# A change to a kernel

A Trainium2 kernel in Tile. Each change is traced through the code before it is run; then its result is given, and at the end why.

## The inputs

From the reference program:

~~~python
kernel_name = 'mk_perceiver_d4_seqx_r4_52ba4f'
~~~

The reference program's inputs, by name, type and shape:

~~~text
x: float32 [16, 64, 256]
ctx_1024: float32 [16, 1601, 256]
mask_BxSxS2_bk1: bool [16, 64, 1601]
mask_1xSxS2_ff0: float32 [1, 64, 1601]
L0_attn_wq: float32 [256, 64]
L0_attn_bq: float32 [64]
L0_attn_wqc: float32 [64, 128]
L0_attn_bqc: float32 [128]
L0_attn_wqr: float32 [256, 128]
L0_attn_bqr: float32 [128]
L0_attn_wkv: float32 [256, 64]
L0_attn_bkv: float32 [64]
L0_attn_wkr: float32 [256, 128]
L0_attn_bkr: float32 [128]
L0_attn_wkc: float32 [64, 128]
L0_attn_bkc: float32 [128]
L0_attn_wv: float32 [64, 256]
L0_attn_bv: float32 [256]
L0_attn_wo: float32 [256, 256]
L0_attn_bo: float32 [256]
L0_ffn_Wg: float32 [8, 256]
L0_ffn_W1: float32 [8, 682, 256]
L0_ffn_W2: float32 [8, 682, 256]
L0_ffn_W3: float32 [8, 256, 682]
L1_xattn_Wq: float32 [256, 512]
L1_xattn_Wk: float32 [256, 512]
L1_xattn_Wv: float32 [256, 512]
L1_xattn_Wo: float32 [512, 256]
L1_xattn_bo: float32 [256]
L1_attn_w_qkv: float32 [768, 256]
L1_attn_b_qkv: float32 [768]
L1_attn_w_out: float32 [256, 256]
L1_attn_b_out: float32 [256]
L1_ffn_w1: float32 [1024, 256]
L1_ffn_conv_w: float32 [1024, 1, 3]
L1_ffn_conv_b: float32 [1024]
L1_ffn_w2: float32 [256, 1024]
L2_xattn_kernel_q: float32 [1, 1, 256, 256]
L2_xattn_kernel_k: float32 [1, 1, 256, 256]
L2_xattn_kernel_v: float32 [1, 1, 256, 256]
L2_xattn_bias_q: float32 [256]
L2_xattn_bias_k: float32 [256]
L2_xattn_bias_v: float32 [256]
L2_attn_Wq: float32 [256, 256]
L2_attn_Wk: float32 [256, 256]
L2_attn_Wv: float32 [256, 256]
L2_attn_Wfc: float32 [256, 256]
L2_attn_bfc: float32 [256]
L2_attn_gamma: float32 [256]
L2_attn_beta: float32 [256]
L2_ffn_wg_red: float32 [16, 256]
L2_ffn_wg: float32 [8, 16]
L2_ffn_w1: float32 [8, 256, 1024]
L2_ffn_b1: float32 [8, 1024]
L2_ffn_w2: float32 [8, 1024, 256]
L2_ffn_b2: float32 [8, 256]
L3_attn_cpe1_w: float32 [256, 1, 3]
L3_attn_cpe1_b: float32 [256]
L3_attn_norm1_g: float32 [256]
L3_attn_norm1_b: float32 [256]
L3_attn_in_w: float32 [256, 256]
L3_attn_in_b: float32 [256]
L3_attn_actp_w: float32 [256, 256]
L3_attn_actp_b: float32 [256]
L3_attn_dwc_w: float32 [256, 1, 3]
L3_attn_dwc_b: float32 [256]
L3_attn_qk_w: float32 [256, 512]
L3_attn_qk_b: float32 [512]
L3_attn_lepe_w: float32 [256, 1, 3]
L3_attn_lepe_b: float32 [256]
L3_attn_out_w: float32 [256, 256]
L3_attn_out_b: float32 [256]
L3_attn_cpe2_w: float32 [256, 1, 3]
L3_attn_cpe2_b: float32 [256]
L3_attn_norm2_g: float32 [256]
L3_attn_norm2_b: float32 [256]
L3_attn_fc1_w: float32 [256, 1024]
L3_attn_fc1_b: float32 [1024]
L3_attn_fc2_w: float32 [1024, 256]
L3_attn_fc2_b: float32 [256]
L3_ffn_router_w: float32 [8, 256]
L3_ffn_w1: float32 [8, 256, 1024]
L3_ffn_w2: float32 [8, 1024, 256]
~~~

## The kernel

This version passes the check below. Parts that the changes do not touch are left out, as marked.

~~~python
import math
import numpy as np
import concourse.bass as bass
import concourse.tile as tile
from concourse import mybir
F32 = mybir.dt.float32
U8 = mybir.dt.uint8
AF = mybir.ActivationFunctionType
ALU = mybir.AluOpType
AX = mybir.AxisListType
PSUM = bass.MemoryType.PSUM
P = 128
B, S, D = 16, 64, 256
NT = B * S // P
NTOK = B * S
S2 = 1601
NKT = 13
HALVES = ((0, 1024), (1024, S2 - 1024))
HID0 = 682
NC0 = 6
E = 8
CAP = max(1, int(1.25 * NTOK / E * 2))
BIG = 3.0e38
MAGIC = 12582912.0
def _key_rows(kt):
    return min(P, S2 - kt * P)
def _hid0_rows(c):
    return min(P, HID0 - c * P)
def _constants():
    p = np.arange(P)
    cols, at = [], {}
    def put(name, a):
        a = np.asarray(a, np.float64).reshape(P, -1)
        n = sum(c.shape[1] for c in cols)
        at[name] = (n, a.shape[1])
        cols.append(a)
    same = (p[:, None] // S) == (p[None, :] // S)
# ... lines 38 to 66 left out
_PVEC = [
# ... lines 68 to 76 left out
_BVEC = [
# ... lines 78 to 83 left out
    def t(name, *axes):
        return np.ascontiguousarray(a[name].transpose(axes))
# ... lines 86 to 128 left out
class Net:
    def __init__(self, tc, io):
        self.tc, self.nc, self.io = tc, tc.nc, io
        self.flip = 0
        self.fixed = False
    def evac(self, out, in_):
        self.flip ^= 1
        if self.flip:
            self.nc.scalar.copy(out, in_)
        else:
            self.nc.vector.tensor_copy(out, in_)
    def pinned(self, ins):
        if self.fixed:
            self.tc.keep_in_program_order(ins)
    def mm(self, out, lhsT, rhs, start=True, stop=True):
        self.pinned(self.nc.tensor.matmul(out, lhsT, rhs, start=start, stop=stop))
    def tr(self, out, in_):
        n = in_.shape[0]
        self.pinned(self.nc.tensor.transpose(out, in_, self.ident[:n, :n]))
    def psum(self, pool, shape, tag):
        return pool.tile(shape, F32, tag=tag, name=tag)
    def c(self, name):
        o, n = self.cat[name]
        return self.cst[:, o : o + n]
    def pv(self, name):
        o, n = self.pat[name]
        return self.pvec[:, o : o + n]
    def bv(self, i):
        return self.bvec[:, i * D : (i + 1) * D]
    def load_constants(self, pool):
        nc, io = self.nc, self.io
        self.x = pool.tile([P, NT, D], F32, tag="x", name="x")
        nc.sync.dma_start(self.x, io["x"].rearrange("(t p) d -> p t d", p=P))
        self.cat = _constants()[1]
        self.cst = pool.tile([P, io["cst"].shape[1]], F32, tag="cst", name="cst")
# ... lines 164 to 168 left out
        self.pvec = pool.tile([P, o], F32, tag="pvec", name="pvec")
        nc.scalar.dma_start(self.pvec, io["pvec"])
        self.bvec = pool.tile([P, len(_BVEC) * D], F32, tag="bvec", name="bvec")
        nc.scalar.dma_start(self.bvec, io["bvec"].partition_broadcast(P))
        self.gates = pool.tile([P, 2, 2 * E + 16], F32, tag="gates", name="gates")
# ... lines 174 to 177 left out
        self.b2 = pool.tile([E, D], F32, tag="b2", name="b2")
        nc.scalar.dma_start(self.b2, io["L2_ffn_b2"])
        self.wg2 = pool.tile([E, 16], F32, tag="wg2", name="wg2")
        nc.scalar.dma_start(self.wg2, io["L2_ffn_wg"])
        self.ident = self.c("ident")
    def slot(self, pool, tag, parts):
        n_cols = {"wst": 4096, "stream": 6530}[tag]
        t = pool.tile([P, n_cols], F32, tag=tag, name=tag)
# ... lines 186 to 201 left out
    def load_ctx(self, b):
        cT, cn = self.slot(self.stream, "stream", (self.io["ctxT"][b], self.io["ctx"][b]))
        return cn, cT
    def weights(self, *names):
        return self.slot(self.wpool, "wst", [self.io[n] for n in names])
    def layernorm(self, small, src, out, eps=1e-5):
        nc = self.nc
        for h in range(2):
            mv = small.tile([P, 4, 2], F32, tag="mv", name="mv")
            for i in range(4):
                st = small.tile([P, 6], F32, tag="bst", name="bst")
                nc.vector.bn_stats(st, src[:, 4 * h + i, :])
                nc.vector.bn_aggr(mv[:, i, :], st)
            ve = small.tile([P, 4], F32, tag="ve", name="ve")
            nc.vector.tensor_scalar(ve, mv[:, :, 1], eps, None, ALU.add)
            rs = small.tile([P, 4], F32, tag="rs", name="rs")
# ... lines 218 to 223 left out
    def to_T(self, pp, tag, src, dst, g=None, b=None):
        for h in range(2):
            for kc in range(2):
                ps = self.psum(pp, [P, 512], tag)
                for i in range(4):
                    self.tr(ps[:, i * P : (i + 1) * P], src[:, 4 * h + i, kc * P : (kc + 1) * P])
                o = dst[:, kc, h * 512 : (h + 1) * 512]
                if g is None:
                    self.evac(o, ps)
                else:
                    self.nc.vector.tensor_scalar(
                        o, ps, g[:, kc : kc + 1], b[:, kc : kc + 1], ALU.mult, ALU.add
                    )
    def to_N(self, pp, tag, srcT, dst):
        for t in range(0, NT, 2):
            ps = self.psum(pp, [P, 2, D], tag)
            for i in range(2):
                for kc in range(2):
                    self.tr(
                        ps[:, i, kc * P : (kc + 1) * P], srcT[:, kc, (t + i) * P : (t + i + 1) * P]
                    )
            self.evac(dst[:, t : t + 2, :], ps)
    def norm_T(self, wk, small, pp, tag):
        xn = wk.tile([P, NT, D], F32, tag="xn", name="xn")
        self.layernorm(small, self.x, xn)
        xnT = wk.tile([P, 2, NTOK], F32, tag="xnT", name="xnT")
        self.to_T(pp, tag, xn, xnT)
        return xn, xnT
    def add_bias(self, i):
        for t in range(NT):
            self.nc.gpsimd.tensor_tensor(self.x[:, t, :], self.x[:, t, :], self.bv(i), ALU.add)
    def add_to_x(self, t, ap):
        self.nc.vector.tensor_tensor(self.x[:, t, :], ap, self.x[:, t, :], ALU.add)
    def project_T(self, ps, w, xT, cols, tok):
        n = w.shape[1]
        for kc in range(n):
            self.mm(ps, w[:, kc, cols], xT[:, kc, tok], kc == 0, kc == n - 1)
    def project_N(self, ps, xT, t, w, cols=slice(None)):
        n = w.shape[1]
        for kc in range(n):
            self.mm(ps, xT[:, kc, t * P : (t + 1) * P], w[:, kc, cols], kc == 0, kc == n - 1)
    def probs_T(self, sp, pst, Sx, bias, scale, total):
        nc = self.nc
        nc.scalar.activation(Sx, Sx, AF.Exp, bias=bias, scale=scale, accum_out=total)
        PT = sp.tile([P, NKT, P], F32, tag="PT", name="PT")
        for g in range(0, NKT, 4):
            ps = self.psum(pst, [P, 512], "pst")
            n = min(4, NKT - g)
            for i in range(n):
                kn = _key_rows(g + i)
                self.tr(ps[:kn, i * P : (i + 1) * P], Sx[:, (g + i) * P : (g + i) * P + kn])
            kn = _key_rows(g)
            self.evac(
                PT[:kn, g : g + n, :], ps[:kn, : n * P].rearrange("p (k q) -> p k q", q=P)
            )
        return PT
    def L0_xattn(self, _):
        nc, tc = self.nc, self.tc
        with (
            tc.tile_pool(name="l0x", bufs=1) as wk,
            tc.tile_pool(name="l0xm", bufs=4) as small,
        ):
            Q2 = wk.tile([P, 2, B, 2, S], F32, tag="Q2", name="Q2")
            with (
                tc.tile_pool(name="l0xn", bufs=1) as wn,
                tc.tile_pool(name="l0xn_t", bufs=4, space=PSUM) as pst,
# ... lines 290 to 297 left out
            with (
                tc.tile_pool(name="l0xs", bufs=2) as sp,
                tc.tile_pool(name="l0x_s", bufs=2, space=PSUM) as pss,
                tc.tile_pool(name="l0x_t", bufs=3, space=PSUM) as pst,
                tc.tile_pool(name="l0x_a", bufs=1, space=PSUM) as psa,
            ):
                self.fixed = True
                self.cur = {}
                pairs = {}
                def prepare(b, kc):
                    if kc == 0:
                        cn, cT = self.load_ctx(b)
                        m8 = sp.tile([P, S2], U8, tag="m8", name="m8", bufs=1)
                        nc.sync.dma_start(m8[0:S], self.io["mask0"][b])
                        nc.sync.dma_start(m8[S:P], self.io["mask0"][b])
                        mneg = sp.tile([P, S2], F32, tag="mneg", name="mneg")
                        nc.gpsimd.tensor_scalar(mneg, m8, -10000.0, 1.0, ALU.mult, ALU.mult)
                        tot = small.tile([P, 8], F32, tag="tot", name="tot")
                        self.cur = dict(b=b, cn=cn, cT=cT, mneg=mneg, tot=tot)
                    return dict(self.cur, kc=kc, Sx={}, mx={})
                def scores(st, jj, h):
                    b, kc = st["b"], st["kc"]
                    o, n = HALVES[h]
                    two = (2 * jj, 2 * jj + 1)
                    ps = {j: self.psum(pss, [P, 1024], "pss") for j in two}
                    for c0 in range(0, n, 512):
                        w = min(512, n - c0)
                        for j in two:
                            r = slice(j * 32, j * 32 + 32)
                            self.mm(
                                ps[j][:, c0 : c0 + w],
                                Q2[r, kc, b, :, :].rearrange("p j s -> p (j s)"),
                                st["cT"][r, kc, o + c0 : o + c0 + w],
                            )
                    for j in two:
                        if h == 0:
                            st["Sx"][j] = sp.tile([P, S2], F32, tag="Sx", name="Sx", bufs=8)
                            st["mx"][j] = small.tile([P, 2], F32, tag="mx", name="mx")
                        Sx, mx = st["Sx"][j], st["mx"][j]
                        nc.vector.tensor_tensor_reduce(
                            out=Sx[:, o : o + n], in0=ps[j][:, :n], in1=st["mneg"][:, o : o + n],
                            op0=ALU.add, op1=ALU.max, scale=1.0, scalar=-BIG,
                            accum_out=mx[:, h : h + 1],
                        )
                        if h == 1:
                            nm = small.tile([P, 1], F32, tag="nm", name="nm")
                            nc.vector.tensor_reduce(nm, mx, AX.X, ALU.max, negate=True)
                            k = kc * 4 + j
                            nc.scalar.activation(
                                Sx, Sx, AF.Exp, bias=nm, scale=1.0,
                                accum_out=st["tot"][:, k : k + 1],
                            )
                def turn(st, g):
                    n = min(4, NKT - g)
                    kn = _key_rows(g)
                    st["PT"] = {}
                    for j in range(4):
                        ps = self.psum(pst, [P, 4, P], "pst")
                        for i in range(n):
                            o = (g + i) * P
                            self.tr(ps[:kn, i, :], st["Sx"][j][:, o : o + kn])
                        PT = sp.tile([P, 4, P], F32, tag="PT", name="PT", bufs=7)
                        self.evac(PT[:kn, :n, :], ps[:kn, :n, :])
                        st["PT"][j] = PT
                def values(st, g, PT):
                    if g == 0:
                        st["acc"] = self.psum(psa, [P, P], "acc")
                    n = min(4, NKT - g)
                    kn = _key_rows(g)
                    for i in range(n):
                        for j in range(4):
                            f = st["kc"] * P + j * 32
                            self.mm(
                                st["acc"][j * 32 : (j + 1) * 32, :],
                                st["cn"][:kn, g + i, f : f + 32], PT[j][:kn, i, :],
                                g + i == 0, g + i == NKT - 1,
                            )
                def finish(st):
                    b, kc, acc = st["b"], st["kc"], st["acc"]
                    t, bo = b // 2, (b % 2) * S
                    if b % 2 == 0 and kc == 0:
                        pairs[t] = (
                            sp.tile([P, 2, P], F32, tag="attT", name="attT"),
                            small.tile([P, 8, 2], F32, tag="rec", name="rec"),
                        )
                    aT, rec = pairs[t]
                    o = aT[:, kc, bo : bo + S]
                    par = self.c("par")
                    nc.vector.tensor_scalar(o, acc[:, 0:S], par[:, 0:1], None, ALU.mult)
                    nc.vector.scalar_tensor_tensor(
                        o, acc[:, S:P], par[:, 1:2], o, ALU.mult, ALU.add
                    )
                    if kc:
                        for i in range(2):
                            nc.vector.reciprocal(
                                rec[bo : bo + S, :, i], st["tot"][i * S : (i + 1) * S, :]
                            )
                def back(t):
                    aT, rec = pairs[t]
                    ps = self.psum(pst, [P, 16, 16], "pst")
                    flat = ps.rearrange("p h d -> p (h d)")
                    for c in range(2):
                        self.tr(flat[:, c * P : (c + 1) * P], aT[:, c, :])
                    att = sp.tile([P, 16, 16], F32, tag="att", name="att", bufs=1)
                    nc.vector.tensor_tensor(
                        att, ps,
                        rec.rearrange("p a j -> p (a j)").unsqueeze(2).to_broadcast([P, 16, 16]),
                        ALU.mult,
                    )
                    nc.gpsimd.tensor_tensor(
                        self.x[:, t, :], self.x[:, t, :], att.rearrange("p h d -> p (h d)"),
                        ALU.add,
                    )
                last, late, due = None, None, None
                for u in [(b, kc) for b in range(B) for kc in range(2)] + [None, None]:
                    st = prepare(*u) if u is not None else None
                    for i in range(4):
                        if st is not None:
                            scores(st, i // 2, i % 2)
                        if last is not None:
                            PT = last.get("PT")
                            turn(last, 4 * i)
                            if i:
                                values(last, 4 * (i - 1), PT)
                        if i == 0 and late is not None:
                            values(late, 12, late["PT"])
                            finish(late)
                            if late["b"] % 2 and late["kc"]:
                                due = late["b"] // 2
                        if i == 2 and due is not None:
                            back(due)
                            due = None
                    late, last = last, st
                self.fixed = False
    def load_L1_xattn(self):
        return self.weights("L1_xattn_Wq", "L1_WkT", "L1_xattn_Wv", "L1_xattn_Wo")
    def L1_xattn(self, w):
        nc, tc = self.nc, self.tc
        Wq, WkT, Wv, Wo = w
        HD = 64
        G = 4
        with (
            tc.tile_pool(name="l1x", bufs=1) as wk,
            tc.tile_pool(name="l1xm", bufs=4) as small,
            tc.tile_pool(name="l1x_t", bufs=2, space=PSUM) as pst,
        ):
            qT = wk.tile([P, 4, NTOK], F32, tag="qT", name="qT")
            with tc.tile_pool(name="l1xn", bufs=1) as wn:
                _, xnT = self.norm_T(wn, small, pst, "pst")
                self.add_bias(2)
                for c in range(4):
                    for h in range(2):
                        ps = self.psum(pst, [P, 512], "pst")
                        tok = slice(h * 512, (h + 1) * 512)
                        self.project_T(ps, Wq, xnT, slice(c * P, (c + 1) * P), tok)
                        self.evac(qT[:, c, tok], ps)
            with (
                tc.tile_pool(name="l1xs", bufs=2) as sp,
                tc.tile_pool(name="l1x_s", bufs=2, space=PSUM) as pss,
                tc.tile_pool(name="l1x_a", bufs=2, space=PSUM) as psa,
            ):
                for b in range(B):
                    if b % G == 0:
                        qk = sp.tile([P, 2, G, 8, S], F32, tag="qk", name="qk")
                        tok = slice(b * S, (b + G) * S)
                        for h in range(8):
                            r = (h % 2) * HD
                            ps = self.psum(pst, [P, 2, G * S], "pst")
                            for c in range(2):
# ... lines 467 to 469 left out
                                )
                            self.evac(
                                qk[:, :, :, h, :], ps.rearrange("p c (g s) -> p c g s", s=S)
                            )
                    cn, cT = self.load_ctx(b)
                    bo = (b % 2) * S
                    if b % 2 == 0:
                        oT = sp.tile([P, 4, P], F32, tag="oT", name="oT")
                    for j in range(4):
                        q = qk[:, :, b % G, 2 * j : 2 * j + 2, :].rearrange("p c h s -> p c (h s)")
                        Sx = sp.tile([P, S2], F32, tag="Sx", name="Sx")
                        mx = small.tile([P, 2], F32, tag="mx", name="mx")
                        for h, (o, n) in enumerate(HALVES):
                            ps = self.psum(pss, [P, 1024], "pss")
                            for c0 in range(0, n, 512):
                                wd = min(512, n - c0)
                                for c in range(2):
                                    self.mm(
# ... lines 488 to 490 left out
                            nc.vector.tensor_scalar(
                                Sx[:, o : o + n], ps[:, :n], HD**-0.5, None, ALU.mult, ALU.max,
                                accum_out=mx[:, h : h + 1],
                            )
                        nm = small.tile([P, 1], F32, tag="nm", name="nm")
                        nc.vector.tensor_reduce(nm, mx, AX.X, ALU.max, negate=True)
                        tot = small.tile([P, 1], F32, tag="tot", name="tot")
                        PT = self.probs_T(sp, pst, Sx, nm, 1.0, tot)
                        acc = self.psum(psa, [P, D], "acc")
                        for kt in range(NKT):
                            kn = _key_rows(kt)
                            self.mm(acc, PT[:kn, kt, :], cn[:kn, kt, :], kt == 0, kt == NKT - 1)
                        rec = small.tile([P, 1], F32, tag="rec", name="rec")
                        nc.vector.reciprocal(rec, tot)
                        Z = sp.tile([P, D], F32, tag="Z", name="Z")
                        nc.vector.tensor_scalar(Z, acc, rec, None, ALU.mult)
                        ps = self.psum(pst, [P, 2, P], "pst")
                        for c in range(2):
                            self.tr(ps[:, c, :], Z[:, c * P : (c + 1) * P])
                        ZT = sp.tile([P, 2, P], F32, tag="ZT", name="ZT")
                        self.evac(ZT, ps)
                        po = self.psum(pst, [P, S], "pst")
                        for i in range(2):
                            r = i * HD
                            for c in range(2):
# ... lines 516 to 519 left out
                                )
                        self.evac(oT[:, j, bo : bo + S], po)
                    if b % 2:
                        py = self.psum(pst, [P, D], "pst")
# ... lines 524 to 526 left out
    def load_L2_xattn(self):
        return self.weights("L2_kq", "L2_kk", "L2_kv", "mask1T")
    def L2_xattn(self, w):
# ... lines 530 to 532 left out
        with (
            tc.tile_pool(name="l2x", bufs=1) as wk,
            tc.tile_pool(name="l2xs", bufs=2) as sp,
            tc.tile_pool(name="l2xm", bufs=4) as small,
            tc.tile_pool(name="l2x_k", bufs=2, space=PSUM) as psk,
            tc.tile_pool(name="l2x_t", bufs=2, space=PSUM) as pst,
            tc.tile_pool(name="l2x_o", bufs=2, space=PSUM) as pso,
        ):
            _, xnT = self.norm_T(wk, small, pst, "pst")
            qT = wk.tile([P, 2, NTOK], F32, tag="qT", name="qT")
            for c in range(2):
                for h in range(2):
                    ps = self.psum(pst, [P, 512], "pst")
                    tok = slice(h * 512, (h + 1) * 512)
                    self.project_T(ps, Kq, xnT, slice(c * P, (c + 1) * P), tok)
                    nc.scalar.activation(qT[:, c, tok], ps, AF.Relu, bias=bq[:, c : c + 1])
            nc.vector.tensor_scalar(qT, qT, D**-0.5, None, ALU.mult)
            for b in range(B):
                cn, cT = self.load_ctx(b)
                kT = sp.tile([P, 2, S2], F32, tag="kT", name="kT")
# ... lines 553 to 564 left out
                v = sp.tile([P, NKT, D], F32, tag="v", name="v")
# ... lines 566 to 577 left out
                L = sp.tile([P, NKT, S], F32, tag="L", name="L")
# ... lines 579 to 602 left out
    def L3_xattn(self, _):
        nc, tc = self.nc, self.tc
        with (
            tc.tile_pool(name="l3x", bufs=1) as wk,
            tc.tile_pool(name="l3xs", bufs=2) as sp,
            tc.tile_pool(name="l3xm", bufs=4) as small,
        ):
            xnT = wk.tile([P, 2, NTOK], F32, tag="xnT", name="xnT")
            with (
                tc.tile_pool(name="l3xn", bufs=1) as wn,
                tc.tile_pool(name="l3xn_t", bufs=4, space=PSUM) as pst,
            ):
                xn = wn.tile([P, NT, D], F32, tag="xn", name="xn")
                self.layernorm(small, self.x, xn)
                self.to_T(pst, "pst", xn, xnT)
            with (
                tc.tile_pool(name="l3x_s", bufs=7, space=PSUM) as pss,
                tc.tile_pool(name="l3x_a", bufs=1, space=PSUM) as psa,
            ):
                self.fixed = True
                ctx, attT = {}, {}
                def prepare(b, kc):
                    if kc == 0:
                        ctx[b] = self.load_ctx(b)
                    q8 = sp.tile([P, 8, S], F32, tag="q8", name="q8")
                    nc.gpsimd.tensor_tensor(
                        q8,
                        xnT[:, kc, b * S : (b + 1) * S].unsqueeze(1).to_broadcast([P, 8, S]),
                        self.c("hm8").unsqueeze(2).to_broadcast([P, 8, S]),
                        ALU.mult,
                    )
                    Pr = sp.tile([P, NKT, 4, P], F32, tag="Pr", name="Pr")
                    return dict(b=b, kc=kc, q8=q8, Pr=Pr, cn=ctx[b][0], cT=ctx[b][1])
                def scores(st, g):
                    n = min(4, NKT - g)
                    kn = _key_rows(g)
                    ps = [self.psum(pss, [P, 4, P], "pss") for _ in range(4)]
                    for i in range(n):
                        keys = slice((g + i) * P, (g + i) * P + kn)
                        for j in range(4):
                            r = slice(j * 32, j * 32 + 32)
                            self.mm(
                                ps[j][:kn, i, :], st["cT"][r, st["kc"], keys],
                                st["q8"][r, 2 * j : 2 * j + 2, :].rearrange("p h s -> p (h s)"),
                            )
                    for j in range(4):
                        nc.scalar.activation(
                            st["Pr"][:kn, g : g + n, j, :], ps[j][:kn, :n, :], AF.Silu
                        )
                def values(st, g):
                    if g == 0:
                        st["acc"] = self.psum(psa, [P, P], "acc")
                    n = min(4, NKT - g)
                    kn = _key_rows(g)
                    for kt in range(g, g + n):
                        for j in range(4):
                            f = st["kc"] * P + j * 32
                            self.mm(
                                st["acc"][j * 32 : (j + 1) * 32, :], st["cn"][:kn, kt, f : f + 32],
                                st["Pr"][:kn, kt, j, :], kt == 0, kt == NKT - 1,
                            )
                def finish(st):
                    b, kc, acc = st["b"], st["kc"], st["acc"]
                    if b % 2 == 0 and kc == 0:
                        attT[b // 2] = sp.tile([P, 2, P], F32, tag="attT", name="attT")
                    aT = attT[b // 2]
                    o = aT[:, kc, (b % 2) * S : (b % 2 + 1) * S]
                    par = self.c("par")
                    nc.vector.tensor_scalar(o, acc[:, 0:S], par[:, 0:1], None, ALU.mult)
                    nc.vector.scalar_tensor_tensor(
                        o, acc[:, S:P], par[:, 1:2], o, ALU.mult, ALU.add
                    )
                def back(t):
                    ps = self.psum(psa, [P, 2, P], "acc")
                    for c in range(2):
                        self.tr(ps[:, c, :], attT[t][:, c, :])
                    self.add_to_x(t, ps.rearrange("p c d -> p (c d)"))
# ... lines 680 to 697 left out
    def out_proj(self, wk, pst, att, Wo, t):
        ps = self.psum(pst, [P, 2, P], "pst")
        for kc in range(2):
            self.tr(ps[:, kc, :], att[:, kc * P : (kc + 1) * P])
        aT = wk.tile([P, 2, P], F32, tag="aT", name="aT", bufs=2)
        self.evac(aT, ps)
        py = self.psum(pst, [P, D], "pst")
        for kc in range(2):
            self.mm(py, aT[:, kc, :], Wo[:, kc, :], kc == 0, kc == 1)
        self.add_to_x(t, py)
    def load_L0_attn(self):
        return self.weights(
            "L0_attn_wq", "L0_attn_wkv", "L0_attn_wqc", "L0_attn_wkc", "L0_attn_wqr", "L0_attn_wkr",
            "L0_attn_wv", "L0_attn_wo",
        )
    def L0_attn(self, w):
        nc, tc = self.nc, self.tc
        wq, wkv, wqc, wkc, wqr, wkr, wv, wo = w
        H = 16
        with (
            tc.tile_pool(name="l0a", bufs=1) as wk,
            tc.tile_pool(name="l0as", bufs=2) as sp,
            tc.tile_pool(name="l0am", bufs=4) as small,
            tc.tile_pool(name="l0a_t", bufs=4, space=PSUM) as pst,
            tc.tile_pool(name="l0a_a", bufs=2, space=PSUM) as psa,
        ):
            _, xnT = self.norm_T(wk, small, pst, "pst")
            self.add_bias(1)
            qT = wk.tile([P, 2, NTOK], F32, tag="qT", name="qT")
            kT = wk.tile([P, 2, NTOK], F32, tag="kT", name="kT")
            for dst, w1, b1, w2, b2, wr, br in (
                (qT, wq, "bq", wqc, "bqc", wqr, "bqr"), (kT, wkv, "bkv", wkc, "bkc", wkr, "bkr"),
            ):
                b1, b2, br = (self.pv(f"L0_attn_{n}") for n in (b1, b2, br))
                cl = wk.tile([64, NTOK], F32, tag="cl", name="cl", bufs=2)
                for h in range(2):
# ... lines 734 to 742 left out
                    r = sp.tile([P, 8, S], F32, tag="r", name="r")
                    r2 = r.rearrange("p b s -> p (b s)")
                    nc.vector.tensor_scalar(r2, ps, br, None, ALU.add)
                    sw = sp.tile([P, 8, S], F32, tag="sw", name="sw")
# ... lines 747 to 755 left out
            v = wk.tile([P, NT, D], F32, tag="v", name="v")
# ... lines 757 to 760 left out
            for t in range(NT):
                tok = slice(t * P, (t + 1) * P)
                Sx = sp.tile([P, H, P], F32, tag="Sx", name="Sx")
                for kc in range(2):
                    k8 = sp.tile([P, 8, P], F32, tag="k8", name="k8")
# ... lines 766 to 777 left out
                mx = small.tile([P, H], F32, tag="mx", name="mx")
# ... lines 779 to 783 left out
                tot = small.tile([P, H], F32, tag="tot", name="tot")
                nc.vector.tensor_reduce(tot, Sx, AX.X, ALU.add)
                rec = small.tile([P, H], F32, tag="rec", name="rec")
                nc.vector.reciprocal(rec, tot)
                acc = self.psum(psa, [P, H, 16], "acc")
                for g in range(0, H, 4):
# ... lines 790 to 792 left out
                    PT = sp.tile([P, 4, P], F32, tag="PT", name="PT")
# ... lines 794 to 797 left out
                att = sp.tile([P, H, 16], F32, tag="att", name="att")
# ... lines 799 to 802 left out
    def elu1_T(self, sp, out, ps, bias, shape):
        nc = self.nc
        e = sp.tile(shape, F32, tag="elu_e", name="elu_e")
        nc.vector.tensor_scalar(e, ps, bias, 0.0, ALU.add, ALU.min)
        nc.scalar.activation(e, e, AF.Exp)
        nc.vector.tensor_scalar(out, ps, bias, 0.0, ALU.add, ALU.max)
        nc.gpsimd.tensor_tensor(out, out, e, ALU.add)
    def load_L1_attn(self):
        return self.weights("L1_wqkvT", "L1_woutT")
    def L1_attn(self, w):
        nc, tc = self.nc, self.tc
        wqkv, wout = w
        H = 16
        bqkv = self.pv("L1_attn_b_qkv")
        with (
            tc.tile_pool(name="l1a", bufs=1) as wk,
            tc.tile_pool(name="l1as", bufs=2) as sp,
            tc.tile_pool(name="l1am", bufs=4) as small,
            tc.tile_pool(name="l1a_t", bufs=4, space=PSUM) as pst,
            tc.tile_pool(name="l1a_a", bufs=2, space=PSUM) as psa,
        ):
            _, xnT = self.norm_T(wk, small, pst, "pst")
            self.add_bias(4)
            qkT = wk.tile([P, 4, NTOK], F32, tag="qkT", name="qkT")
# ... lines 827 to 832 left out
            v = wk.tile([P, NT, H, 17], F32, tag="v", name="v")
# ... lines 834 to 840 left out
            for t in range(NT):
                tok = slice(t * P, (t + 1) * P)
                acc = self.psum(psa, [P, H, 17], "acc")
                for kc in range(2):
                    q8 = sp.tile([P, 8, P], F32, tag="q8", name="q8")
# ... lines 846 to 849 left out
                    for g in range(2):
                        ps = self.psum(pst, [P, 4, P], "pst")
                        self.mm(ps, qkT[:, 2 + kc, tok], q8[:, 4 * g : 4 * g + 4, :])
                        AT = sp.tile([P, 4, P], F32, tag="AT", name="AT")
# ... lines 854 to 859 left out
                den = small.tile([P, H], F32, tag="den", name="den")
                nc.vector.tensor_scalar(den, acc[:, :, 16], 1e-6, None, ALU.add)
                nc.vector.reciprocal(den, den)
                att = sp.tile([P, H, 16], F32, tag="att", name="att")
# ... lines 864 to 867 left out
    def load_L2_attn(self):
        return self.weights("L2_attn_Wq", "L2_attn_Wk", "L2_attn_Wv", "L2_attn_Wfc")
    def L2_attn(self, w):
        nc, tc = self.nc, self.tc
        Wq, Wk, Wv, Wfc = w
        with (
            tc.tile_pool(name="l2a", bufs=1) as wk,
            tc.tile_pool(name="l2as", bufs=2) as sp,
            tc.tile_pool(name="l2am", bufs=4) as small,
            tc.tile_pool(name="l2a_t", bufs=4, space=PSUM) as pst,
        ):
            _, xnT = self.norm_T(wk, small, pst, "pst")
            self.add_bias(6)
            qT = wk.tile([P, 2, NTOK], F32, tag="qT", name="qT")
            kT = wk.tile([P, 2, NTOK], F32, tag="kT", name="kT")
# ... lines 883 to 889 left out
            out = wk.tile([P, NT, D], F32, tag="out", name="out")
            for t in range(NT):
                tok = slice(t * P, (t + 1) * P)
                v = sp.tile([P, D], F32, tag="v", name="v")
# ... lines 894 to 899 left out
                Sx = sp.tile([P, P], F32, tag="Sx", name="Sx")
# ... lines 901 to 903 left out
                nm = small.tile([P, 1], F32, tag="nm", name="nm")
                nc.vector.tensor_reduce(nm, Sx, AX.X, ALU.max, negate=True)
                tot = small.tile([P, 1], F32, tag="tot", name="tot")
                nc.scalar.activation(Sx, Sx, AF.Exp, bias=nm, scale=1.0, accum_out=tot)
                rec = small.tile([P, 1], F32, tag="rec", name="rec")
# ... lines 909 to 911 left out
                PT = sp.tile([P, P], F32, tag="PT", name="PT")
# ... lines 913 to 917 left out
            oT = wk.tile([P, 2, NTOK], F32, tag="oT", name="oT")
# ... lines 919 to 923 left out
    def first_max(self, small, lg, tag):
        nc = self.nc
        shape = [P, NT, E]
        m = small.tile([P, NT, 1], F32, tag=f"m{tag}", name=f"m{tag}")
        nc.vector.tensor_reduce(m, lg, AX.X, ALU.max)
        oh = small.tile(shape, F32, tag=f"oh{tag}", name=f"oh{tag}")
# ... lines 930 to 933 left out
        lo = small.tile([P, NT, 1], F32, tag=f"lo{tag}", name=f"lo{tag}")
# ... lines 935 to 937 left out
    def top2(self, small, lg):
# ... lines 939 to 941 left out
        lg2 = small.tile(shape, F32, tag="lg2", name="lg2")
        nc.vector.scalar_tensor_tensor(lg2, oh1, -BIG, lg, ALU.mult, ALU.add)
        m2, oh2 = self.first_max(small, lg2, "b")
        e2 = small.tile([P, NT, 1], F32, tag="e2", name="e2")
        nc.vector.tensor_tensor(e2, m2, m1, ALU.subtract)
        nc.scalar.activation(e2, e2, AF.Exp)
        g1 = small.tile([P, NT, 1], F32, tag="g1", name="g1")
        nc.vector.tensor_scalar(g1, e2, 1.0, None, ALU.add)
        nc.vector.reciprocal(g1, g1)
        g2 = small.tile([P, NT, 1], F32, tag="g2", name="g2")
        nc.vector.tensor_tensor(g2, e2, g1, ALU.mult)
        return oh1, g1, oh2, g2
    def mix(self, small, oh1, g1, oh2, g2):
        nc = self.nc
        shape = [P, NT, E]
        gate = small.tile(shape, F32, tag="gate", name="gate")
        nc.vector.tensor_tensor(gate, oh1, g1.to_broadcast(shape), ALU.mult)
        nc.vector.tensor_tensor(oh2, oh2, g2.to_broadcast(shape), ALU.mult)
        nc.vector.tensor_tensor(gate, gate, oh2, ALU.add)
        return gate
    def gate_logits(self, small, pp, xT, w):
        ps = self.psum(pp, [P, NT, E], "pst")
        for t in range(NT):
            self.project_N(ps[:, t, :], xT, t, w)
        lg = small.tile([P, NT, E], F32, tag="lg", name="lg")
        self.nc.vector.tensor_copy(lg, ps)
        return lg
    def weigh(self, acc, po, gate, t, e):
        g, a = gate[:, t, e : e + 1], acc[:, t, :]
        if e == 0:
            self.nc.vector.tensor_scalar(a, po, g, None, ALU.mult)
        else:
            self.nc.vector.scalar_tensor_tensor(a, po, g, a, ALU.mult, ALU.add)
        if e == E - 1:
            self.nc.gpsimd.tensor_tensor(self.x[:, t, :], self.x[:, t, :], a, ALU.add)
    def experts(self, wk, sp, psh, pso, xnT, gate, w1, w2, bias):
        nc = self.nc
        NH = 8
        acc = wk.tile([P, NT, D], F32, tag="acc", name="acc")
        for e in range(E):
            W1, W2 = self.slot(self.stream, "stream", (self.io[w1][e], self.io[w2][e]))
            for h in range(2):
                tok = slice(h * 512, (h + 1) * 512)
                hT = sp.tile([P, NH, 512], F32, tag="hT", name="hT")
# ... lines 986 to 995 left out
    def L0_ffn(self, _):
        nc, tc = self.nc, self.tc
        with (
            tc.tile_pool(name="l0f", bufs=1) as wk,
            tc.tile_pool(name="l0fs", bufs=2) as sp,
            tc.tile_pool(name="l0fm", bufs=1) as small,
            tc.tile_pool(name="l0fb", bufs=4) as stat,
            tc.tile_pool(name="l0f_t", bufs=2, space=PSUM) as pst,
            tc.tile_pool(name="l0f_h", bufs=2, space=PSUM) as psh,
            tc.tile_pool(name="l0f_o", bufs=2, space=PSUM) as pso,
        ):
# ... lines 1007 to 1009 left out
            acc = wk.tile([P, NT, D], F32, tag="acc", name="acc")
            for e in range(E):
# ... lines 1012 to 1014 left out
                for h in range(2):
                    tok = slice(h * 512, (h + 1) * 512)
                    hT = sp.tile([P, NC0, 512], F32, tag="hT", name="hT")
                    for c in range(NC0):
# ... lines 1019 to 1024 left out
                        s = sp.tile([P, 512], F32, tag="s", name="s")
# ... lines 1026 to 1037 left out
    def L2_ffn(self, _):
        nc, tc = self.nc, self.tc
        shape = [P, NT, E]
        with (
            tc.tile_pool(name="l2f", bufs=1) as wk,
            tc.tile_pool(name="l2fs", bufs=2) as sp,
            tc.tile_pool(name="l2fm", bufs=1) as small,
            tc.tile_pool(name="l2fb", bufs=4) as stat,
            tc.tile_pool(name="l2f_t", bufs=2, space=PSUM) as pst,
            tc.tile_pool(name="l2f_h", bufs=4, space=PSUM) as psh,
            tc.tile_pool(name="l2f_o", bufs=2, space=PSUM) as pso,
        ):
            _, xnT = self.norm_T(wk, stat, pst, "pst")
            sq = small.tile([E, 16], F32, tag="sq", name="sq")
            nc.vector.tensor_tensor(sq, self.wg2, self.wg2, ALU.mult)
            nr = small.tile([E, 1], F32, tag="nr", name="nr")
# ... lines 1054 to 1057 left out
            wu = small.tile([E, 16], F32, tag="wu", name="wu")
# ... lines 1059 to 1061 left out
            wuT = small.tile([16, 1, E], F32, tag="wuT", name="wuT")
            nc.vector.tensor_copy(wuT[:, 0, :], ps[:16, :])
            xr = small.tile([16, 1, NTOK], F32, tag="xr", name="xr")
# ... lines 1065 to 1073 left out
            score = small.tile([P, NT, 1], F32, tag="score", name="score")
            nc.vector.tensor_reduce(score, lg, AX.X, ALU.add)
            nc.vector.reciprocal(score, score)
            gate = small.tile(shape, F32, tag="gate", name="gate")
            nc.vector.tensor_tensor(gate, oh, score.to_broadcast(shape), ALU.mult)
            gT = small.tile([E, NTOK], F32, tag="gT", name="gT")
# ... lines 1080 to 1089 left out
    def L3_ffn(self, _):
        nc, tc = self.nc, self.tc
        with (
            tc.tile_pool(name="l3f", bufs=1) as wk,
            tc.tile_pool(name="l3fs", bufs=2) as sp,
            tc.tile_pool(name="l3fm", bufs=1) as small,
            tc.tile_pool(name="l3fb", bufs=4) as stat,
            tc.tile_pool(name="l3f_t", bufs=2, space=PSUM) as pst,
            tc.tile_pool(name="l3f_h", bufs=4, space=PSUM) as psh,
            tc.tile_pool(name="l3f_o", bufs=2, space=PSUM) as pso,
        ):
# ... lines 1101 to 1103 left out
            for k, oh in enumerate((oh1, oh2)):
                flat = oh.rearrange("p t e -> p (t e)")
                cum = small.tile([P, NT, E], F32, tag=f"cum{k}", name=f"cum{k}")
                ps = self.psum(pst, [P, NT * E], "pst")
                self.mm(ps, self.c("ones"), flat)
                tot = small.tile([P, NT, E], F32, tag=f"tot{k}", name=f"tot{k}")
# ... lines 1110 to 1122 left out
    def quant_weight(self, small, pst, w):
# ... lines 1124 to 1126 left out
        a = small.tile([P, 1], F32, tag="wa", name="wa")
        nc.vector.tensor_reduce(a, wf, AX.X, ALU.add, apply_absolute_value=True)
        ps = self.psum(pst, [P, 1], "pst")
        self.mm(ps, self.c("ones"), a)
        m = small.tile([P, 1], F32, tag="wm", name="wm")
        nc.vector.tensor_scalar(m, ps, 1.0 / n, 1e-5, ALU.mult, ALU.max)
        s = small.tile([P, 1], F32, tag="ws", name="ws")
# ... lines 1134 to 1137 left out
    def token_scale(self, small, am, tag):
        nc = self.nc
        s = small.tile([P, NT], F32, tag=f"s{tag}", name=f"s{tag}")
        nc.vector.tensor_scalar(s, am, 1e-5, None, ALU.max)
        nc.vector.reciprocal(s, s)
        nc.vector.tensor_scalar(s, s, 127.0, None, ALU.mult)
        i = small.tile([P, NT], F32, tag=f"i{tag}", name=f"i{tag}")
        nc.vector.reciprocal(i, s)
        return s, i
    def load_L1_ffn(self):
        return self.weights("L1_w1T", "L1_w2T")
    def L1_ffn(self, w):
        nc, tc = self.nc, self.tc
        w1, w2 = w
        NH = 8
        cw, cb = self.pv("L1_ffn_conv_w"), self.pv("L1_ffn_conv_b")
        with (
            tc.tile_pool(name="l1f", bufs=1) as wk,
            tc.tile_pool(name="l1fs", bufs=2) as sp,
            tc.tile_pool(name="l1fm", bufs=1) as small,
            tc.tile_pool(name="l1fb", bufs=4) as stat,
            tc.tile_pool(name="l1f_t", bufs=4, space=PSUM) as pst,
            tc.tile_pool(name="l1f_o", bufs=2, space=PSUM) as pso,
        ):
            self.quant_weight(small, pst, w1)
            self.quant_weight(small, pst, w2)
            xn = wk.tile([P, NT, D], F32, tag="xn", name="xn")
            self.layernorm(stat, self.x, xn)
            am = small.tile([P, NT], F32, tag="am", name="am")
# ... lines 1167 to 1173 left out
            xT = wk.tile([P, 2, NTOK], F32, tag="xT", name="xT")
            self.to_T(pst, "pst", xn, xT)
            hT = wk.tile([P, NH, NTOK], F32, tag="hT", name="hT")
# ... lines 1177 to 1193 left out
            am2 = small.tile([P, NT, 2], F32, tag="am2", name="am2")
# ... lines 1195 to 1202 left out
            amh = small.tile([P, NT], F32, tag="amh", name="amh")
            nc.vector.tensor_reduce(amh, am2, AX.X, ALU.max)
            s, inv = self.token_scale(small, amh, "h")
            sB = wk.tile([P, NTOK], F32, tag="sB", name="sB")
            for h in range(2):
                ps = self.psum(pst, [P, 512], "pst")
                for i in range(4):
                    t = 4 * h + i
                    dg = sp.tile([P, P], F32, tag="dg", name="dg")
# ... lines 1212 to 1230 left out
        for kc in range(2):
# ... lines 1232 to 1241 left out
    def load_L3_attn(self):
        return self.weights("L3_attn_in_w", "L3_attn_actp_w", "L3_attn_qk_w", "L3_attn_out_w")
    def L3_attn(self, w):
# ... lines 1245 to 1247 left out
        NH = 8
        with (
            tc.tile_pool(name="l3a", bufs=1) as wk,
            tc.tile_pool(name="l3as", bufs=2) as sp,
            tc.tile_pool(name="l3am", bufs=4) as small,
            tc.tile_pool(name="l3a_t", bufs=4, space=PSUM) as pst,
            tc.tile_pool(name="l3a_o", bufs=2, space=PSUM) as pso,
        ):
            def T(slot, name):
                return wk.tile([P, 2, NTOK], F32, tag=f"s{slot}", name=name)
            def N(slot, name):
                return wk.tile([P, NT, D], F32, tag=f"s{slot}", name=name)
            def each(w, src, fn):
                for c in range(2):
                    for h in range(2):
                        tok = slice(h * 512, (h + 1) * 512)
                        ps = self.psum(pst, [P, 512], "pst")
                        self.project_T(ps, w, src, slice(c * P, (c + 1) * P), tok)
                        fn(c, tok, ps)
# ... lines 1267 to 1296 left out
            for t in range(NT):
                ps = self.psum(pst, [P, D], "pst")
                self.project_N(ps, xi, t, qk_w, slice(D, 2 * D))
                z = sp.tile([P, D], F32, tag="z", name="z")
                nc.vector.tensor_tensor(z, ps, self.bv(7), ALU.add)
                e = sp.tile([P, D], F32, tag="ez", name="ez")
# ... lines 1303 to 1313 left out
            for h in range(2):
# ... lines 1315 to 1319 left out
                for i, op in ((0, ALU.subtract), (1, ALU.add)):
                    ta = sp.tile([P, 4, P], F32, tag="ta", name="ta")
                    nc.vector.tensor_tensor(ta, k2[:, :, :, i], cs, ALU.mult)
                    tb = sp.tile([P, 4, P], F32, tag="tb", name="tb")
                    nc.gpsimd.tensor_tensor(tb, k2[:, :, :, 1 - i], sn, ALU.mult)
                    nc.vector.tensor_tensor(r2[:, :, :, i], ta, tb, op)
            ks = small.tile([P, 2, B], F32, tag="ks", name="ks", bufs=1)
# ... lines 1327 to 1334 left out
            for c in range(2):
                for h in range(2):
                    pn = self.psum(pst, [P, 512], "pst")
                    pd = self.psum(pso, [P, 512], "pso")
                    for i in range(8):
# ... lines 1340 to 1345 left out
                        kv = sp.tile([P, P], F32, tag="kv", name="kv")
                        nc.vector.tensor_tensor(kv, pk, self.c("blk"), ALU.mult)
                        km = sp.tile([P, P], F32, tag="km", name="km")
# ... lines 1349 to 1354 left out
                    z = sp.tile([P, 512], F32, tag="zr", name="zr")
# ... lines 1356 to 1377 left out
            for q in range(4):
                tok = slice(q * 256, (q + 1) * 256)
                hT = wk.tile([P, NH, 256], F32, tag=f"s{(1, 4)[q % 2]}", name="hT")
# ... lines 1381 to 1390 left out
    STAGES = (
# ... lines 1392 to 1394 left out
    def run(self, out, stages=STAGES):
        tc = self.tc
        with (
            tc.tile_pool(name="const", bufs=1) as const,
            tc.tile_pool(name="wst", bufs=2) as self.wpool,
            tc.tile_pool(name="stream", bufs=2) as self.stream,
# ... lines 1401 to 1403 left out
            def load(n):
                if n is not None and n not in held:
                    f = getattr(self, f"load_{n}", None)
                    held[n] = f() if f else None
# ... lines 1408 to 1413 left out
def build(nc, arrays, stages=Net.STAGES):
    io = {}
    for name, a in arrays.items():
        dt = U8 if a.dtype == bool else F32
        io[name] = nc.dram_tensor(f"in_{name}_dram", a.shape, dt, kind="ExternalInput").ap()
    out = nc.dram_tensor("out_0_dram", (NTOK, D), F32, kind="ExternalOutput").ap()
    with tile.TileContext(nc) as tc:
        Net(tc, io).run(out, stages)
def kernel(**inputs):
    import concourse.bacc as bacc
    from concourse.bass_utils import run_bass_kernel_spmd
    nc = bacc.Bacc("TRN2", target_bir_lowering=False, num_devices=1)
    arrays = _layout(inputs)
    build(nc, arrays)
    r = run_bass_kernel_spmd(nc, [{f"in_{k}_dram": v for k, v in arrays.items()}], core_ids=[0])
    return r.results[0]["out_0_dram"].reshape(B, S, D)
~~~

## The check

Each version is built for the chip and then run in the instruction-level simulator with its race detector on. The run must end, and the outputs must be finite and agree with the reference within bounds. A version can fail by a data race, a semaphore race, a deadlock, NaN or inf, wrong values, a read of memory that it has not written, or a refusal by the build. The simulator fills memory that was never written with NaN and refuses most reads of bytes that still belong to an earlier tile. Tile gives a tile its slot at its first write; tiles of one tag take their slots in the order in which the code first writes them, while other ready work may be reordered; a deadlock over slots is found when the kernel is built.

## Change 1, to the kernel above

~~~diff
--- before.py
+++ after.py
@@ -339,26 +339,30 @@
                             op0=ALU.add, op1=ALU.max, scale=1.0, scalar=-BIG,
                             accum_out=mx[:, h : h + 1],
                         )
-                        if h == 1:
-                            nm = small.tile([P, 1], F32, tag="nm", name="nm")
-                            nc.vector.tensor_reduce(nm, mx, AX.X, ALU.max, negate=True)
-                            k = kc * 4 + j
-                            nc.scalar.activation(
-                                Sx, Sx, AF.Exp, bias=nm, scale=1.0,
-                                accum_out=st["tot"][:, k : k + 1],
-                            )
+                def expo(st, j):
+                    nm = small.tile([P, 1], F32, tag="nm", name="nm")
+                    nc.vector.tensor_reduce(nm, st["mx"][j], AX.X, ALU.max, negate=True)
+                    k = st["kc"] * 4 + j
+                    nc.scalar.activation(
+                        st["Sx"][j], st["Sx"][j], AF.Exp, bias=nm, scale=1.0,
+                        accum_out=st["tot"][:, k : k + 1],
+                    )
                 def turn(st, g):
                     n = min(4, NKT - g)
                     kn = _key_rows(g)
-                    st["PT"] = {}
+                    st.setdefault("PT", {})[g] = {}
                     for j in range(4):
                         ps = self.psum(pst, [P, 4, P], "pst")
                         for i in range(n):
                             o = (g + i) * P
                             self.tr(ps[:kn, i, :], st["Sx"][j][:, o : o + kn])
                         PT = sp.tile([P, 4, P], F32, tag="PT", name="PT", bufs=7)
-                        self.evac(PT[:kn, :n, :], ps[:kn, :n, :])
-                        st["PT"][j] = PT
+                        o, i = PT[:kn, :n, :], ps[:kn, :n, :]
+                        if j % 2 == 0 or (g and j == 3 and n == 4):
+                            nc.scalar.copy(o, i)
+                        else:
+                            nc.vector.tensor_copy(o, i)
+                        st["PT"][g][j] = PT
                 def values(st, g, PT):
                     if g == 0:
                         st["acc"] = self.psum(psa, [P, P], "acc")
@@ -409,24 +413,31 @@
                         ALU.add,
                     )
                 last, late, due = None, None, None
+                wait = []
                 for u in [(b, kc) for b in range(B) for kc in range(2)] + [None, None]:
                     st = prepare(*u) if u is not None else None
                     for i in range(4):
                         if st is not None:
                             scores(st, i // 2, i % 2)
-                        if last is not None:
-                            PT = last.get("PT")
-                            turn(last, 4 * i)
-                            if i:
-                                values(last, 4 * (i - 1), PT)
+                            if i % 2:
+                                wait += [(st, 2 * (i // 2)), (st, 2 * (i // 2) + 1)]
                         if i == 0 and late is not None:
-                            values(late, 12, late["PT"])
+                            values(late, 8, late["PT"][8])
+                            values(late, 12, late["PT"][12])
                             finish(late)
                             if late["b"] % 2 and late["kc"]:
                                 due = late["b"] // 2
+                        if last is not None and i:
+                            turn(last, 4 * (i - 1))
+                            if i == 3:
+                                turn(last, 12)
+                            if i > 1:
+                                values(last, 4 * (i - 2), last["PT"][4 * (i - 2)])
                         if i == 2 and due is not None:
                             back(due)
                             due = None
+                        if wait:
+                            expo(*wait.pop(0))
                     late, last = last, st
                 self.fixed = False
     def load_L1_xattn(self):
~~~

### Trace

1. Hunks in order.
- `scores` loses its `if h == 1` tail. A new `expo(st, j)` holds the max, negate and Exp (tags `nm`, `mx`, `Sx`, `tot`).
- `turn` stores PT tiles under `st["PT"][g][j]`, and its evacuation engine becomes a fixed rule. Tags `pst` (PSUM) and `PT` (SBUF, `bufs=7`) keep their sizes.
- The main loop adds the list `wait`. It defers `values` by one more group, shifts `turn` from i to i-1, runs `turn(last, 12)` at i == 3, moves `values(late, 8)` to the next trip, and pops one `expo` per i.

2. Who fills `wait`, and does Exp precede the transposes? For a unit `st`: i=1 appends j=0,1 and pops j=0; i=2 pops j=1; i=3 appends j=2,3 and pops j=2; the next trip's i=0 pops j=3. The first `turn(last, 0)` is at i=1 of that trip, after all four `expo` calls. The second halves of the scores are written at i=1 and i=3, before each append, so `mx` holds both columns when `tensor_reduce` reads it. For the last real unit, `st` is None in the following trip, but `if wait:` still pops j=3 at i=0. This closes.

3. Slots of `mx` (`bufs=4`) and `Sx` (`bufs=8`). At i=0 of a new trip the new `mx` j=0,1 are first written while the old j=3 still awaits its `expo`. The old j=0 and j=1 were popped in the previous trip, so their slots come free without anything later in the code. At i=2 the old j=2 and j=3 are done as well. For `Sx`, the previous unit holds four and the new one takes four. The unit before that was fully turned by `turn(last, 12)` at i=3 of the preceding trip. Eight is enough.

4. Does `tot` reach `finish` complete? `finish(late)` runs two trips after the scores of that unit, and its j=3 `expo` was issued one trip earlier. The keys also match: `late["PT"][8]` and `late["PT"][12]` are set at i=3 of the trip in which that unit was `last`. `turn` reuses the names `o` and `i` only after the inner loop has ended. ScalarE and VectorE may both read PSUM, and both source and destination are fp32. This closes.

5. `acc` (`psa`, `bufs=1`). `values(late, 8)`, `values(late, 12)` and `finish(late)` come at i=0. The next `acc` is first written by `values(last, 0)` at i=2. The earlier tile's readers come before it in the code, so this closes.

6. PT demand, trip by trip. Take the trip with `u = (0, 1)`: `last` is unit (0, 0) and `late` is None, so no PT tile exists at its start.
- i=1: `turn(last, 0)` writes four PT tiles, G0.0 to G0.3. Four slots are taken and there is no `values`.
- i=2: `turn(last, 4)` needs four more, eight in all against seven slots. G4.0 to G4.2 fit. G4.3 must wait for G0.0 to be released, which needs `values(last, 0)`, printed after this turn.

Question: does the wait at G4.3 already lock up? The transposes of `turn(4)` need four `pst` tiles from `bufs=3`. The fourth takes the slot of G4.0's source, whose evacuation has a PT slot. So all the transposes of the turn can issue, and the PE reaches `values(last, 0)`. That reads G0 only, which is fully evacuated. G0.0 is released, then G4.3 is copied. No cycle here. The old code had the same pattern, with `turn(last, 4)` followed by `values(last, 0)`, which agrees with its passing at seven buffers.

7. i=3 of the same trip. The code order is `turn(last, 8)`, `turn(last, 12)`, then `values(last, 4 * (i - 2), ...)`, which is `values(last, 4)`. G0 is free after `values(last, 0)`. G4.0 to G4.3 occupy four slots, leaving three.
- `turn(8)`: G8.0, G8.1 and G8.2 take the three slots. G8.3 needs the release of a G4 tile, and every G4 tile is read by `values(last, 4)`.
- `turn(12)`: `n = min(4, 13 - 12) = 1` and `kn = 1601 - 1536 = 65`. Its four tiles G12.0 to G12.3 come after G8.3 in the order of the tag, so none can be written before G8.3 has its slot.

Demand before `values(last, 4)` is therefore 4 + 4 + 4 = 12 tiles against 7 slots.

8. Can the PE nevertheless get to `values(last, 4)`? Its way passes the transposes of `turn(12)`, which write `pst` tiles of `tc.tile_pool(name="l0x_t", bufs=3, space=PSUM)`.
- The source tile of G8.3 keeps one `pst` slot, because its evacuation waits for a PT slot.
- The source of G12.0 takes the second; its evacuation also waits for a PT slot.
- The source of G12.1 takes the third, likewise.
- The source of G12.2 has no slot. It needs G8.3, G12.0 or G12.1 evacuated, and each of those needs a G4 release.

9. Might `values(last, 4)` be moved ahead of the G12.2 transpose? Both `mm` and `tr` go through `self.pinned(...)`, which calls `self.tc.keep_in_program_order(ins)` while `self.fixed` is True, and `self.fixed = True` covers the whole loop. So the `values(last, 4)` matmuls stay behind the G12.2 transpose. The cycle closes: the G12.2 transpose waits for a `pst` slot, held by G8.3's source; G8.3's copy waits for a PT slot held by G4; G4 waits for the `values(last, 4)` matmuls; those wait behind the G12.2 transpose. Engine choice for the copies does not matter, since the wait is for slots.

10. Could `pst` or PT have more room than counted? The text still reads `tag="PT", name="PT", bufs=7`, and the diff shows it as an unchanged line. PSUM has 8 banks per partition by the Trainium skill's PSUM page, and the pools take 2 x 2 (`pss`) + 3 (`pst`) + 1 (`psa`) = 8, so no spare `pst` slot exists. The `back` call at i=2 only adds a `pst` user. Reordering of other ready work cannot help, since every way to a G4 release runs through the pinned PE sequence.

11. Remaining place: the carry-over into the next trip. G8 and G12 are eight tiles against seven slots, so G12.3's copy would wait for `values(late, 8)` at the next i=0. The PE would reach that after `scores`, which uses `pss`, so this alone would not lock. It is never reached.

12. Weighing. The Exp deferral, the `mx`, `Sx` and `acc` slots and the dictionary keys all close. The slot cycle of steps 7 to 9 appears at the first trip with a `last` unit, does not depend on timing, and is met while slots are being assigned at build time, before any value is computed. The forecast is a deadlock over `PT` and `pst` slots, reported by the build.

Verdict before the run: it deadlocks (chance of passing: 3 in 100).

### Result

The version deadlocked.

~~~text
DeadlockException: Deadlock detected!
Tile stream_860 (needed by I-861, InstDMACopy from kernel.py::193) is waiting for a slot of tag 'stream' (without tag= or offset=, a tile's tag is its name) of pool 'stream' (bufs=2); all of that tag's slots are held by stream_188, stream_432.
Tile wst_9514 (needed by I-9515, InstDMACopy from kernel.py::193) is waiting for a slot of tag 'wst' (without tag= or offset=, a tile's tag is its name) of pool 'wst' (bufs=2); all of that tag's slots are held by wst_7923, wst_80.
Tile PT_395 (needed by I-396, InstTensorCopy from kernel.py::362) is waiting for a slot of tag 'PT' (without tag= or offset=, a tile's tag is its name) of pool 'l0xs' (bufs=7); all of that tag's slots are held by PT_318, PT_325, PT_332, PT_339, PT_374, PT_381, PT_388.
Tile pst_405 (needed by I-406, InstMatmult from kernel.py::147) is waiting for a slot of tag 'pst' (without tag= or offset=, a tile's tag is its name) of pool 'l0x_t' (bufs=3); all of that tag's slots are held by pst_390, pst_397, pst_401.
Tile m8_1724 (needed by I-1725, InstDMACopy from kernel.py::311) is waiting for a slot of tag 'm8' (without tag= or offset=, a tile's tag is its name) of pool 'l0xs' (bufs=1); all of that tag's slots are held by m8_1296.
Tile mneg_1299 (needed by I-1300, InstTensorScalarPtr from kernel.py::314) is waiting for a slot of tag 'mneg' (without tag= or offset=, a tile's tag is its name) of pool 'l0xs' (bufs=2); all of that tag's slots are held by mneg_439, mneg_867.
If the tiles on a line above must be live at the same time, raise bufs= for their tag or give some of them another tag.
  line 1438, in kernel: build(nc, arrays)
  line 1431, in build: with tile.TileContext(nc) as tc:
~~~

## Trying a fix

Steps 7 to 9 found it: `PT_395` is G8.3, its seven holders are G4 and G8.0 to G8.2, and `pst_405` is G12.2's source, behind `pst_390`, `pst_397` and `pst_401`. A repair must put `values(last, 4)` ahead of `turn(last, 12)`; this adds no buffer.

~~~diff
--- before.py
+++ after.py
@@ -430,8 +430,8 @@
                         if last is not None and i:
                             turn(last, 4 * (i - 1))
+                            if i > 1:
+                                values(last, 4 * (i - 2), last["PT"][4 * (i - 2)])
                             if i == 3:
                                 turn(last, 12)
-                            if i > 1:
-                                values(last, 4 * (i - 2), last["PT"][4 * (i - 2)])
                         if i == 2 and due is not None:
                             back(due)
~~~

At G8.3 only one `pst` slot is held, so the PE reaches `values(last, 4)` and G4 is released. G8 and G12 then need eight PT slots of seven: G12.3 waits for `values(late, 8)`, behind scores that use `pss` only, with one `pst` slot held. The risk is a scheduler that lets G12.3's VectorE copy hold back the score reductions, but G8.3's similar waits suggest otherwise. Space totals stay unchanged. Chance of passing: 88 in 100.

The patched version passed the check.

The run confirms that `values(last, 4)` ahead of `turn(last, 12)` cures the fault with `bufs=7` unchanged, and that G12.3's wait for `values(late, 8)` does not lock up; the patched version was not run on a chip. At i == 3 only `turn(last, 8)` still stands before that reader. The `expo` deferral and the carry of group 8 stay. The comparison with G8.3 was weak, since the rule in `turn` puts G8.3's copy on ScalarE and G12.3's on VectorE; the passing run, not that comparison, settles the point. The word "must" was too strong as well: the message also names a larger `bufs=`, which was not tried.

## Why change 1 failed

The rule is that a tile waits until a slot of its tag is free; the message states it. An instruction pinned behind one that waits for such a slot cannot be what frees the slot.

In the original kernel one turn of four tiles stood between two calls of `values`. Demand reached eight, only the last copy waited and held one `pst` slot, and the PE still reached the reader.

On a chip. The build stops while the instructions are being ordered, so no program exists and nothing reaches a chip.

The trace in hindsight. Steps 7 to 9 decided it, and they hold. Step 9 took the meaning of `keep_in_program_order` from its name, since its body is not printed; the stuck matmul I-406 fits that reading. The failing run also settles the doubt in step 6: `turn(last, 4)` did not lock, because the holders already include three tiles of group 8. Step 11, the carry into the next trip, was not reached by the failing build; the patched version has that carry and passed, which agrees with the step.

To carry over. When a software-pipelined loop on a pinned engine moves a consumer behind a further producer, count the tiles written before the consumer against `bufs`, then check whether the PSUM source tiles of the stalled copies still let that engine reach the consumer.
